# A change to a kernel

A Trainium2 kernel in Tile for eight cores. Each change is traced through the code before it is run; then its result is given, and at the end why.

## The inputs

From the reference program:

~~~python
kernel_name = 'mk_seq_preln_d1_jaxref_r8_125019'
_drawn_inputs = setup_float32
def setup_float32(seed: int=0):
    np.random.seed(seed)
    _w = jnp.asarray
    def _L0_attn_setup():
        import jax, jax.numpy as jnp
        import numpy as np
        B, S, HID = (1, 256, 512)
        NH, NKV = (32, 8)
        HD = HID // NH
        GROUPS = NH // NKV
        ROPE_THETA = 10000.0
        def _rope_cos_sin(seq_len, head_dim, dtype=jnp.float32):
            inv_freq = 1.0 / ROPE_THETA ** (jnp.arange(0, head_dim, 2, dtype=jnp.float32) / head_dim)
            t = jnp.arange(seq_len, dtype=jnp.float32)
            freqs = jnp.outer(t, inv_freq)
            emb = jnp.concatenate([freqs, freqs], axis=-1)
            return (jnp.cos(emb).astype(dtype), jnp.sin(emb).astype(dtype))
        def _rotate_half(x):
            x1, x2 = jnp.split(x, 2, axis=-1)
            return jnp.concatenate([-x2, x1], axis=-1)
        def _apply_rope(x, cos, sin):
            return x * cos[None, None] + _rotate_half(x) * sin[None, None]
        key = jax.random.key(0)
        k1, k2, k3, k4, k5 = jax.random.split(key, 5)
        return {'hidden_states': jax.random.normal(k1, (B, S, HID), jnp.float32), 'Wq': jax.random.normal(k2, (NH * HD, HID), jnp.float32) * 0.02, 'Wk': jax.random.normal(k3, (NKV * HD, HID), jnp.float32) * 0.02, 'Wv': jax.random.normal(k4, (NKV * HD, HID), jnp.float32) * 0.02, 'Wo': jax.random.normal(k5, (HID, NH * HD), jnp.float32) * 0.02}
    _L0_attn_in = _L0_attn_setup()
    def _L0_ffn_setup():
        import jax, jax.numpy as jnp
        import numpy as np
        HIDDEN = 512
        INTER = 1376
        key = jax.random.key(0)
        k0, k1, k2, k3 = jax.random.split(key, 4)
        scale_h = 1.0 / np.sqrt(HIDDEN)
        scale_i = 1.0 / np.sqrt(INTER)
        return {'x': jax.random.normal(k0, (4, 32, HIDDEN), dtype=jnp.float32), 'w_gate': jax.random.normal(k1, (INTER, HIDDEN), dtype=jnp.float32) * scale_h, 'w_up': jax.random.normal(k2, (INTER, HIDDEN), dtype=jnp.float32) * scale_h, 'w_down': jax.random.normal(k3, (HIDDEN, INTER), dtype=jnp.float32) * scale_i}
    _L0_ffn_in = _L0_ffn_setup()
    _d = {'L0_attn_hidden_states': _L0_attn_in['hidden_states'], 'L0_attn_Wq': _L0_attn_in['Wq'], 'L0_attn_Wk': _L0_attn_in['Wk'], 'L0_attn_Wv': _L0_attn_in['Wv'], 'L0_attn_Wo': _L0_attn_in['Wo'], 'L0_ffn_w_gate': _L0_ffn_in['w_gate'], 'L0_ffn_w_up': _L0_ffn_in['w_up'], 'L0_ffn_w_down': _L0_ffn_in['w_down']}
    _x0 = _d['L0_attn_hidden_states']
    _d['L0_attn_hidden_states'] = jax.random.normal(jax.random.fold_in(jax.random.key(0), 1), (2, 1024, 512), dtype=_x0.dtype)
    del _x0
    return _d
def setup_float32(seed=0):
    import zlib
    import numpy as np
    out = dict(_drawn_inputs(seed))
    spreads = {}
    factors = {'L0_attn_Wq': 8.0, 'L0_attn_Wk': 8.0, 'L0_attn_Wv': 2.691, 'L0_attn_Wo': 2.788}
    for name, (base, spread) in spreads.items():
        noise = np.random.default_rng([zlib.crc32(name.encode()), seed]).standard_normal(out[name].shape)
        drawn = base * np.exp(spread * noise) if base else spread * noise
        out[name] = jnp.asarray(drawn.astype(out[name].dtype))
    for name, factor in factors.items():
        out[name] = (out[name] * factor).astype(out[name].dtype)
    return out
def setup_inputs():
    return {k: jnp.asarray(v).astype(jnp.bfloat16) for k, v in setup_float32(0).items()}
~~~

## The kernel

This version passes the check below.

~~~python
from contextlib import ExitStack
import numpy as np
import ml_dtypes
from concourse import bass, mybir
from concourse.libnrt import PhysicalAddress, get_dma_mask_from_physical, logical_to_physical_core_id
F32 = mybir.dt.float32
BF = mybir.dt.bfloat16
FP = mybir.dt.float16
I32 = mybir.dt.int32
AF = mybir.ActivationFunctionType
OP = mybir.AluOpType
AX = mybir.AxisListType
NEG = -1.0e9
GUESS = 28.0
THRESH = 0.2495
GROUPS = [list(range(8))]
def input_shard_spec():
    return {"L0_attn_hidden_states": ("core_a", None, None)}
def _tables():
    inv = 1.0 / 10000.0 ** (np.arange(0, 16, 2, dtype=np.float32) / 16.0)
    t = np.arange(1024, dtype=np.float32)
    fr = np.outer(t, inv)
    cos = np.concatenate([np.cos(fr), np.cos(fr)], -1)
    sin = np.concatenate([-np.sin(fr), np.sin(fr)], -1)
    cs = np.stack([cos, sin], 1).astype(np.float16)
    kcs = np.ascontiguousarray(cs.reshape(8, 128, 2, 16).transpose(1, 2, 0, 3))
    qcs = np.ascontiguousarray(cs.reshape(2, 128, 4, 2, 16).transpose(2, 1, 3, 0, 4))
    v = np.arange(32)
    p = np.arange(128)
    L = np.zeros((4, 128, 128), np.float32)
    for i in range(4):
        m = (4 * v[:, None] + i < p[None]) & (p[None] <= 4 * v[:, None] + i + 4)
        L[i] = np.tile(np.where(m, NEG, 0.0), (4, 1))
    R = np.tile(np.where(v[:, None] >= v[None], 1.0, 0.0), (4, 1))
    tt = np.arange(128)
    kk = np.arange(512)
    M = np.stack([np.where(kk[None] <= 4 * tt[:, None] + i, 0.0, NEG) for i in range(4)])
    pos = 4 * tt[None] + np.arange(4)[:, None]
    sh = np.select([pos < 1, pos < 2, pos < 4, pos < 8, pos < 16, pos < 32], [0.0, 6.0, 11.0, 16.0, 20.0, 24.0], GUESS) / 8.0
    G = np.stack([sh, -sh], -1).astype(np.float32)
    bf = ml_dtypes.bfloat16
    return G, kcs, qcs, L.astype(bf), R.astype(bf), M.astype(bf), np.eye(128, dtype=np.float32)
def kernel(tc, ins, outs):
    nc = tc.nc
    x = ins["L0_attn_hidden_states"]
    wq, wk, wv, wo = (ins["L0_attn_W" + s] for s in "qkvo")
    wg, wu, wd = ins["L0_ffn_w_gate"], ins["L0_ffn_w_up"], ins["L0_ffn_w_down"]
    out = outs[0]
    pid = nc.partition_id()
    own = pid % 4
    G_h, kcs_h, qcs_h, L_h, R_h, M_h, eye = _tables()
    dram = lambda a, n: nc.inline_tensor(a, name=n)
    kcs_d, qcs_d = dram(kcs_h, "kcs_d"), dram(qcs_h, "qcs_d")
    G_d = dram(G_h, "G_d")
    L_d, R_d, M_d = dram(L_h, "L_d"), dram(R_h, "R_d"), dram(M_h, "M_d")
    eyef_d = dram(eye.astype(np.float16), "eyef_d")
    eyeb_d = dram(eye.astype(ml_dtypes.bfloat16), "eyeb_d")
    with ExitStack() as es:
        sb = es.enter_context(tc.sbuf_pool(name="sb", bufs=1))
        wk_ = es.enter_context(tc.sbuf_pool(name="wk", bufs=2))
        pp = es.enter_context(tc.sbuf_pool(name="pp", bufs=6))
        sps = es.enter_context(tc.psum_pool(name="sps", bufs=3))
        spo = es.enter_context(tc.psum_pool(name="spo", bufs=1))
        spm = es.enter_context(tc.psum_pool(name="spm", bufs=1))
        def wide(dt=F32):
            return sps.tile([128, 2, 512 if dt == F32 else 1024], dt, name="S", tag="S")
        def bank(shape, dt=F32, big=False):
            if big:
                return sps.tile(shape, dt, name="S", tag="S")
            return spm.tile(shape, dt, name="mp", tag="misc")
        xT = sb.tile([128, 4, 1024], BF, name="xT")
        wkvT = sb.tile([128, 4, 256], BF, name="wkvT")
        wqT = sb.tile([128, 4, 512], BF, name="wqT")
        woT = sb.tile([128, 4, 512], BF, name="woT")
        wgT = sb.tile([128, 4, 1376], BF, name="wgT")
        wuT = sb.tile([128, 4, 1376], BF, name="wuT")
        wdT = sb.tile([128, 11, 512], BF, name="wdT")
        xo = sb.tile([128, 2, 512], BF, name="xo")
        kcs = sb.tile([128, 2, 8, 16], FP, name="kcs")
        qcs = sb.tile([128, 2, 2, 16], FP, name="qcs")
        Lm = sb.tile([128, 128], BF, name="Lm")
        Rm = sb.tile([128, 32], BF, name="Rm")
        Mk = sb.tile([128, 512], BF, name="Mk")
        idf = sb.tile([128, 128], FP, name="idf")
        idb = sb.tile([128, 128], BF, name="idb")
        onesb = sb.tile([128, 128], BF, name="onesb")
        ones1 = sb.tile([128, 128], FP, name="ones1")
        Gs = sb.tile([128, 2, 2], F32, name="Gs")
        mhalf = sb.tile([128, 4], F32, name="mhalf")
        x0 = x[0]
        xor = x0.rearrange("(c t four) h -> t c (four h)", c=2, four=4)[:, :, bass.ds(own * 512, 512)]
        tiny = sb.tile([128, 1], F32, name="tiny")
        nc.vector.memset(mhalf[:], -0.5)
        nc.vector.memset(tiny[:], 1.0e-37)
        nc.vector.memset(Gs[:, 1, 0:1], GUESS / 8.0)
        nc.vector.memset(Gs[:, 1, 1:2], -GUESS / 8.0)
        hot = sb.tile([128, 512], BF, name="hot")
        junk = sb.tile([128, 4], F32, name="junk")
        nc.vector.memset(onesb[:], 1.0 / 512.0)
        nc.gpsimd.memset(ones1[:], 1.0)
        nc.vector.memset(hot[:], 0.0)
        nc.sync.dma_start_transpose(wkvT[:, :, 0:128], wk[:, :])
        nc.sync.dma_start_transpose(xT[:, :, 0:512], x0[0:512, :])
        nc.sync.dma_start_transpose(wqT[:], wq[:, :])
        nc.sync.dma_start_transpose(wkvT[:, :, 128:256], wv[:, :])
        nc.sync.dma_start_transpose(xT[:, :, 512:1024], x0[512:1024, :])
        nc.sync.dma_start(Mk[:], M_d.rearrange("i t k -> t i k")[:, bass.ds(own, 1), :])
        nc.sync.dma_start(Lm[:], L_d.rearrange("i t k -> t i k")[:, bass.ds(own, 1), :])
        nc.sync.dma_start(Rm[:], R_d[:])
        nc.sync.dma_start(idb[:], eyeb_d[:])
        nc.sync.dma_start_transpose(woT[:], wo[:, :])
        nc.sync.dma_start_transpose(wgT[:], wg[:, :])
        nc.sync.dma_start_transpose(wuT[:], wu[:, :])
        nc.sync.dma_start_transpose(wdT[:, 0:10, :], wd[:, 0:1280])
        nc.sync.dma_start_transpose(wdT[:, 10:11, :], wd[:, 1248:1376])
        nc.scalar.dma_start(xo[:, 0:1, :], xor[:, 0:1, :])
        nc.gpsimd.dma_start(idf[:], eyef_d[:])
        nc.gpsimd.dma_start(qcs[:], qcs_d.rearrange("i t a c d -> t i (a c d)")[:, bass.ds(own, 1), :])
        nc.gpsimd.dma_start(kcs[:], kcs_d[:])
        nc.gpsimd.dma_start(xo[:, 1:2, :], xor[:, 1:2, :])
        nc.gpsimd.dma_start(Gs[:, 0:1, :], G_d.rearrange("i t k -> t i k")[:, bass.ds(own, 1), :])
        KT = [sb.tile([128, 2, 512], FP, name=f"KT{b}") for b in range(2)]
        V = [sb.tile([128, 4, 8, 32], BF, name=f"V{b}") for b in range(2)]
        ktok = [sb.tile([128, 4, 8, 32], FP, name=f"ktok{b}") for b in range(2)]
        qtok = [sb.tile([128, 32, 32], FP, name=f"qtok{c}") for c in range(2)]
        qsel = [sb.tile([128, 2, 4, 32], FP, name=f"qsel{c}") for c in range(2)]
        for b in range(2):
            nc.vector.memset(qtok[b][:, :, 16:32], 0.0)
            nc.vector.memset(qsel[b][:, :, :, 16:32], 0.0)
            nc.vector.memset(ktok[b][:, :, :, 17:32], 0.0)
            nc.vector.memset(ktok[b][:, :, :, 16:17], 32.0)
            nc.vector.memset(V[b][:, :, :, 17:32], 0.0)
            nc.vector.memset(V[b][:, :, :, 16:17], 1.0)
        class Stats:
            def __init__(self, n, name):
                self.n = n
                self.st = sb.tile([128, n, 6], F32, name=name + "_st")
                self.mv = sb.tile([128, n, 2], F32, name=name + "_mv")
                self.rs = sb.tile([128, n], F32, name=name + "_rs")
            def bn(self, k, src):
                nc.vector.bn_stats(self.st[:, k, :], src)
            def rstd(self):
                for k in range(self.n):
                    nc.vector.bn_aggr(self.mv[:, k, :], self.st[:, k, :])
                nc.vector.tensor_scalar(self.rs[:], self.mv[:, :, 1], 1e-5, None, OP.add)
                nc.gpsimd.tensor_tensor(self.rs[:], self.rs[:], mhalf[:, 0:self.n], OP.pow)
                return self
        wC = sb.tile([128, 4, 256], FP, name="wkvC")
        def centred(a, eng):
            cs = slice(128 * a, 128 * a + 128)
            mp = wide()
            for c in range(4):
                nc.tensor.matmul(mp[:, 0, 0:128], onesb[:], wkvT[:, c, cs], start=c == 0, stop=c == 3)
            yield
            mean = mp[:, 0, 0:128]
            if eng is nc.gpsimd:
                wm = sb.tile([128, 128], F32, name="wm")
                nc.scalar.copy(wm[:], mean)
                mean = wm[:]
                yield
            eng.tensor_tensor(wC[:, :, cs], wkvT[:, :, cs], mean.unsqueeze(1).to_broadcast([128, 4, 128]), OP.subtract)
        def k_project(b, mp):
            for k in range(4):
                kt = 4 * b + k
                for c in range(4):
                    nc.tensor.matmul(mp[:, k, :], xT[:, c, kt * 128:(kt + 1) * 128], wC[:, c, 0:128], start=c == 0 and k == 0, stop=c == 3, skip_group_check=True)
        kraws = [sb.tile([128, 4, 8, 16], FP, name=f"kraw{b}") for b in range(2)]
        def kv_rope(b, eng):
            kraw = kraws[b]
            t1 = sb.tile([128, 4, 8, 16], FP, name=f"kt1{b}")
            t2 = sb.tile([128, 4, 8, 16], FP, name=f"kt2{b}")
            cos, sin = (kcs[:, a, 4 * b:4 * b + 4, :].unsqueeze(2) for a in range(2))
            eng.tensor_tensor(t1[:], kraw[:], cos.to_broadcast([128, 4, 8, 16]), OP.mult)
            yield
            for d, s in ((slice(0, 8), slice(8, 16)), (slice(8, 16), slice(0, 8))):
                eng.tensor_tensor(t2[:, :, :, d], kraw[:, :, :, s], sin[:, :, :, d].to_broadcast([128, 4, 8, 8]), OP.mult)
                yield
            eng.tensor_tensor(t1[:], t1[:], t2[:], OP.add)
            yield
            for k in range(4):
                eng.tensor_scalar(ktok[b][:, k, :, 0:16], t1[:, k], krs[b][:, k:k + 1], None, OP.mult)
        def k_transpose(b, tp):
            for h in range(2):
                for k in range(4):
                    nc.tensor.transpose(tp[:, h, k, :], ktok[b][:, k, 4 * h:4 * h + 4, :], idf[:])
        sq = [sb.tile([128, 4, 512], BF, name=f"xsq{b}") for b in range(2)]
        krs = [sb.tile([128, 4], F32, name=f"krs{b}") for b in range(2)]
        def square(b, c, eng):
            src = xT[:, c, 512 * b:512 * b + 512]
            if eng is nc.scalar:
                nc.scalar.activation(sq[b][:, c], src, AF.Square)
            else:
                eng.tensor_tensor(sq[b][:, c], src, src, OP.mult)
        def sums(b, a, st):
            for k in range(4):
                for c in range(4):
                    src = sq[b][:, c, k * 128:(k + 1) * 128] if a else xT[:, c, 512 * b + k * 128:512 * b + (k + 1) * 128]
                    nc.tensor.matmul(st[:, b, a, k:k + 1], src, onesb[:, 0:1], start=b == 0 and a == 0 and k == 0 and c == 0, stop=c == 3, skip_group_check=True)
        def krstd(b, st):
            m, rs = sb.tile([128, 4], F32, name=f"km{b}"), krs[b]
            nc.vector.tensor_copy(m[:], st[:, b, 0, :])
            yield
            nc.vector.tensor_tensor(m[:], m[:], m[:], OP.mult)
            yield
            nc.vector.scalar_tensor_tensor(rs[:], st[:, b, 1, :], 1e-5, m[:], OP.add, OP.subtract)
            nc.gpsimd.tensor_tensor(rs[:], rs[:], mhalf[:], OP.pow)
        def v_project(b, mp):
            for k in range(4):
                for c in range(4):
                    nc.tensor.matmul(mp[:, k, :], xT[:, c, 512 * b + k * 128:512 * b + 128 + k * 128], wC[:, c, 128:256], start=c == 0 and k == 0, stop=c == 3, skip_group_check=True)
        def v_out(b, mp):
            for k in range(4):
                nc.scalar.activation(V[b][:, k, :, 0:16], mp[:, k, :].rearrange("p (g d) -> p g d", d=16), AF.Identity, scale=krs[b][:, k:k + 1])
        wq5 = wqT[:].rearrange("p k (h g j d) -> p k h j g d", h=2, g=4, j=4)
        def transpose4(src, dt, idt, name, eng=None):
            tp = bank([128, 4, 128], dt)
            for k in range(4):
                nc.tensor.transpose(tp[:, k, :], src[:, k * 128:(k + 1) * 128], idt[:])
            t = wk_.tile([128, 4, 128], dt, name=name)
            (eng or nc.vector.tensor_copy)(t[:], tp[:])
            yield
            return t
        def q_norm(c, st):
            xn = wk_.tile([128, 512], FP, name="xn")
            nc.vector.tensor_scalar(xn[:], xo[:, c, :], st.mv[:, 0, 0:1], st.rs[:, 0:1], OP.subtract, OP.mult)
            return xn
        def q_project(c, xnT):
            mp = bank([128, 32, 16], F32, True)
            for h in range(2):
                for k in range(4):
                    nc.tensor.matmul(mp[:, 16 * h:16 * h + 16, :].rearrange("p (j g) d -> p j g d", g=4), xnT[:, k, :], wq5[:, k, h],
                                     start=k == 0 and h == 0, stop=k == 3, skip_group_check=True)
            return mp
        def q_out(c, mp, both=True):
            qraw = wk_.tile([128, 32, 16], FP, name="qraw")
            sq = wk_.tile([128, 32, 16], F32, name="sq")
            nc.scalar.copy(qraw[:], mp[:])
            if both:
                nc.scalar.activation(sq[:], mp[:], AF.Square)
            return qraw, sq
        def q_rope(c, qraw):
            q = qtok[c]
            t1 = wk_.tile([128, 32, 16], FP, name="qo1")
            t2 = wk_.tile([128, 32, 16], FP, name="qo2")
            nc.gpsimd.tensor_tensor(t1[:], qraw[:], qcs[:, 0, c, :].unsqueeze(1).to_broadcast([128, 32, 16]), OP.mult)
            yield
            for d, s in ((slice(0, 8), slice(8, 16)), (slice(8, 16), slice(0, 8))):
                nc.vector.tensor_tensor(t2[:, :, d], qraw[:, :, s], qcs[:, 1, c, d].unsqueeze(1).to_broadcast([128, 32, 8]), OP.mult)
            yield
            nc.vector.tensor_tensor(q[:, :, 0:16], t1[:], t2[:], OP.add)
        def q_back(c, sq):
            q, big = qtok[c], c == 0
            n2 = wk_.tile([128, 32], F32, name="n2")
            top = wk_.tile([128, 1], F32, name="top")
            sel = wk_.tile([128, 32], F32, name="sel")
            qs = wk_.tile([128, 2, 4, 64], FP, name="qs")
            nc.vector.tensor_reduce(n2[:], sq[:], AX.X, OP.add)
            nc.vector.tensor_reduce(top[:], n2[:], AX.X, OP.max)
            yield
            nc.vector.scalar_tensor_tensor(qs[:].rearrange("p h j (g d) -> p (h j g) d", d=16), n2[:].unsqueeze(2).to_broadcast([128, 32, 16]), top[:],
                                           q[:, :, 0:16], OP.is_ge, OP.mult)
            nc.vector.tensor_tensor(qs[:, :, 0:2], qs[:, :, 0:2], qs[:, :, 2:4], OP.add)
            nc.vector.tensor_tensor(qsel[c][:, :, :, 0:16], qs[:, :, 0].rearrange("p h (g d) -> p h g d", d=16),
                                    qs[:, :, 1].rearrange("p h (g d) -> p h g d", d=16), OP.add)
            nc.vector.tensor_scalar(sel[:], n2[:], top[:], None, OP.is_ge)
            yield
            tp = bank([128, 2, 128], FP)
            for h in range(2):
                nc.tensor.transpose(tp[:, h, :], qsel[c][:, h], idf[:])
            pass
            qsT = wk_.tile([128, 2, 128], FP, name="qsT")
            nc.vector.tensor_copy(qsT[:], tp[:])
            yield
            mx = wk_.tile([128, 2], F32, name="smx")
            for kb in range(c + 1):
                if kb:
                    yield
                S = spo.tile([128, 512], F32, name="O") if kb else bank([128, 512], F32)
                for h in range(2):
                    nc.tensor.matmul(S[:], qsT[:, h, :], KT[kb][:, h, :], start=h == 0, stop=h == 1)
                if kb == c:
                    tr = wk_.tile([128, 512], BF, name="trash")
                    nc.vector.tensor_tensor_reduce(tr[:], S[:], Mk[:], 1.0, NEG * 4, OP.add, OP.max, mx[:, kb:kb + 1])
                else:
                    nc.vector.tensor_reduce(mx[:, kb:kb + 1], S[:], AX.X, OP.max)
            if c == 1:
                nc.vector.tensor_tensor(mx[:, 0:1], mx[:, 0:1], mx[:, 1:2], OP.max)
            nc.vector.tensor_scalar(mx[:, 0:1], mx[:, 0:1], -1.0 / 32.0, Gs[:, c, 0:1], OP.mult, OP.add)
            nc.vector.tensor_scalar(q[:, :, 16], sel[:], mx[:, 0:1], Gs[:, c, 1:2], OP.mult, OP.add)
            yield
            yield from q_transpose(c, False)
        def q_transpose(c, big):
            q = qtok[c]
            QT = wk_.tile([128, 2, 4, 128], FP, name="QT")
            for h in range(2):
                tp = bank([128, 4, 128], FP, big)
                for j in range(4):
                    nc.tensor.transpose(tp[:, j, :], q[:, 16 * h + 4 * j:16 * h + 4 * j + 4, :], idf[:])
                nc.vector.tensor_copy(QT[:, h], tp[:])
                if h == 0:
                    yield QT
            return QT
        lmin = sb.tile([128, 4], F32, name="lmin")
        lmax = sb.tile([128, 4], F32, name="lmax")
        def flag(rl, mp):
            ok = sb.tile([128, 2, 4], F32, name="flo")
            mn = sb.tile([128, 1], BF, name="flm")
            bad = sb.tile([1, 1], I32, name="flb")
            nc.vector.tensor_reduce(lmin[:, 3:4], rl[:].rearrange("p j g -> p (j g)"), AX.X, OP.min)
            nc.vector.tensor_reduce(lmax[:, 3:4], rl[:].rearrange("p j g -> p (j g)"), AX.X, OP.max)
            yield
            nc.vector.tensor_scalar(ok[:, 0], lmin[:], 1.0e-30, None, OP.is_ge)
            nc.vector.tensor_scalar(ok[:, 1], lmax[:], 1.0e26, None, OP.is_le)
            nc.vector.tensor_reduce(mn[:], ok[:].rearrange("p a k -> p (a k)"), AX.X, OP.min)
            yield
            nc.tensor.matmul(mp, mn[:], onesb[:, 0:1], start=True, stop=True)
            yield
            nc.vector.tensor_scalar(bad[:], mp, THRESH, None, OP.is_lt)
            yield
            return nc.values_load(bad[0:1, 0:1], min_val=0, max_val=1)
        def true_max(c):
            q = qtok[c]
            nc.vector.memset(q[:, :, 16:17], 0.0)
            QT = run(q_transpose(c, True))
            ml = sb.tile([128, c + 1, 32], F32, name=f"ml{c}")
            for hd in range(32):
                h, j, gg = hd // 16, hd // 4 % 4, hd % 4
                r = slice(32 * gg, 32 * gg + 32)
                for kb in range(c + 1):
                    S = bank([128, 512], F32, True)
                    nc.tensor.matmul(S[:], QT[r, h, j, :], KT[kb][r, h, :], start=True, stop=True, tile_position=(32 * gg, 0), skip_group_check=True)
                    tr = wk_.tile([128, 512], BF, name="trash")
                    if kb == c:
                        nc.vector.tensor_tensor_reduce(tr[:], S[:], Mk[:], 1.0, NEG * 4, OP.add, OP.max, ml[:, kb, hd:hd + 1])
                    else:
                        nc.vector.tensor_reduce(ml[:, kb, hd:hd + 1], S[:], AX.X, OP.max)
            if c == 1:
                nc.vector.tensor_tensor(ml[:, 0, :], ml[:, 0, :], ml[:, 1, :], OP.max)
            nc.vector.tensor_scalar(q[:, :, 16], ml[:, 0, :], -1.0 / 32.0, None, OP.mult)
            return run(q_transpose(c, True))
        class Attention:
            def __init__(self, c, QT, checked=True):
                self.c, self.QT, self.checked = c, QT, checked
                self.A = wk_.tile([128, 32, 16], FP, name="A")
                self.P = {}
                self.ready = 0
                d = 4 * c
                self.rounds = [(h, kts) for h in range(2) for kts in [(k,) for k in range(d + 1)] + [(d + 1, d + 3), (d + 2,)]]
            def W(self, kt):
                return 128 - max(0, 32 * (kt - 4 * self.c))
            def parts(self, kts):
                o = 0
                for kt in kts:
                    W = self.W(kt)
                    yield kt, W, slice(o, o + 4 * W)
                    o += 4 * W
            def scores(self, h, kts, warm=0):
                QT = self.QT
                S2 = [wide() for _ in range(2)]
                for _ in range(warm):
                    nc.tensor.matmul(S2[0][:, 0, :], onesb[:], hot[:], start=True, stop=True, skip_group_check=True)
                diag = kts[0] >= 4 * self.c
                for m in range(2 if diag else 1):
                    for kt, W, cols in self.parts(kts):
                        for gg in range(4):
                            r = slice(32 * gg, 32 * gg + 32)
                            Sv = S2[gg // 2][:, gg % 2, cols].rearrange("p (j w) -> p j w", w=W)
                            if m == 0:
                                nc.tensor.matmul(Sv, KT[kt // 4][r, h, (kt % 4) * 128:(kt % 4 + 1) * 128], QT[r, h, :, 128 - W:128],
                                                 start=kt == kts[0], stop=not diag, tile_position=(32 * gg, 0), skip_group_check=True)
                            else:
                                nc.tensor.matmul(Sv[:, :, 0:32], Lm[r, :], Rm[r, :].unsqueeze(1).to_broadcast([32, 4, 32]),
                                                 start=False, stop=True, tile_position=(32 * gg, 0), skip_group_check=True)
                n = cols.stop
                P = pp.tile([128, 4, 512], BF, name="P")
                self.P[h, kts] = P
                for gp in range(2):
                    nc.scalar.activation(P[:, 2 * gp:2 * gp + 2, 0:n], S2[gp][:, :, 0:n], AF.Exp, scale=0.25)
            def values(self, h, kts):
                if kts[0] == 0:
                    self.O = spo.tile([128, 4, 128], F32, name="O")
                P = self.P.pop((h, kts))
                last = (h, kts) in (self.rounds[-1], self.rounds[len(self.rounds) // 2 - 1])
                for kt, W, cols in self.parts(kts):
                    for gg in range(4):
                        nc.tensor.matmul(self.O[32 * gg:32 * gg + 32, :, 128 - W:128], V[kt // 4][:, kt % 4, 4 * h + gg, :],
                                         P[:, gg, cols].rearrange("p (j w) -> p j w", w=W),
                                         start=kt == 0, stop=last, tile_position=(0, 32 * gg), skip_group_check=True)
                final = self.c == 1 and h == 1
                if final and len(kts) == 2:
                    self.Os = wk_.tile([128, 4, 128], BF, name="Os")
                    nc.vector.tensor_scalar(self.Os[:, :, 0:64], self.O[:, :, 0:64], 1.0e-37, None, OP.add)
                if last:
                    if final:
                        nc.scalar.activation(self.Os[:, :, 64:128], self.O[:, :, 64:128], AF.Identity, bias=tiny[:])
                    else:
                        self.Os = wk_.tile([128, 4, 128], BF, name="Os")
                        nc.vector.tensor_scalar(self.Os[:], self.O[:], 1.0e-37, None, OP.add)
                    return self.normalise(h, self.Os, self.checked)
            def normalise(self, h, Os, checked=True):
                tp = bank([128, 4, 4, 32], BF)
                for j in range(4):
                    nc.tensor.transpose(tp[:, j, :, :], Os[:, j, :], idb[:])
                pass
                rl = wk_.tile([128, 4, 4], F32, name="rli")
                nc.vector.reciprocal(rl[:], tp[:, :, :, 16])
                nc.vector.tensor_tensor(self.A[:, 16 * h:16 * h + 16, :].rearrange("p (g j) d -> p j g d", j=4),
                                        tp[:, :, :, 0:16], rl[:].unsqueeze(3).to_broadcast([128, 4, 4, 16]), OP.mult)
                k = 2 * self.c + h
                if checked and k == 3:
                    self.rl = rl
                elif checked:
                    nc.vector.tensor_reduce(lmin[:, k:k + 1], rl[:].rearrange("p j g -> p (j g)"), AX.X, OP.min)
                    nc.vector.tensor_reduce(lmax[:, k:k + 1], rl[:].rearrange("p j g -> p (j g)"), AX.X, OP.max)
                self.ready += 1
                if False:
                    yield
        down_next = [False]
        ys = [Stats(1, f"sy{c}") for c in range(2)]
        def rest(c, A, yo):
            y = sb.tile([128, 512], F32, name="y0")
            yn = sb.tile([128, 512], FP, name="yn0")
            yield from rest_a(c, A, y, yn)
            yield from rest_b(c, y, yn, yo)
        def rest_a(c, A, y, yn):
            AT = yield from transpose4(A[:].rearrange("p h d -> p (h d)"), FP, idf, "AT")
            mp = bank([128, 512], F32)
            for k in range(4):
                nc.tensor.matmul(mp[:], AT[:, k, :], woT[:, k, :], start=k == 0, stop=k == 3)
            st = ys[c]
            nc.vector.tensor_tensor(y[:], mp[:], xo[:, c, :], OP.add)
            st.bn(0, y[:])
            st.rstd()
            nc.vector.tensor_scalar(yn[:], y[:], st.mv[:, 0, 0:1], st.rs[:, 0:1], OP.subtract, OP.mult)
            yield
        def ffn_mm(w, ps, t0, n, ynT, first=True):
            for m in range(n):
                s = 1248 if t0 + m == 10 else (t0 + m) * 128
                for k in range(4):
                    nc.tensor.matmul(ps[:, m, :], w[:, k, s:s + 128], ynT[:, k, :], start=k == 0 and m == 0 and first, stop=k == 3, skip_group_check=True)
        def rest_b(c, y, yn, yo):
            busy[0] = True
            ynT = yield from transpose4(yn, FP, idf, "ynT", None)
            hT = wk_.tile([128, 11, 128], BF, name="hT")
            nc.vector.memset(wdT[0:32, 10, :], 0.0)
            def acts(a, b):
                th = sb.tile([128, b - a, 128], BF, name=f"th{a}")
                nc.scalar.activation(th[:], gu[:, 0, a:b], AF.Tanh)
                yield
                h = sb.tile([128, b - a, 128], BF, name=f"sgb{a}")
                nc.vector.scalar_tensor_tensor(h[:], th[:], 1.0, gu[:, 0, a:b], OP.add, OP.mult)
                yield
                nc.vector.tensor_tensor(hT[:, a:b, :], h[:], gu[:, 1, a:b], OP.mult)
            gu = sb.tile([128, 2, 11, 128], BF, name="gu")
            for t0, n in ((0, 1), (1, 2), (3, 2), (5, 2), (7, 2), (9, 2)):
                busy[0] = True
                S = bank([128, 4, 128])
                ffn_mm(wgT, S[:, 0:n], t0, n, ynT)
                ffn_mm(wuT, S[:, 2:2 + n], t0, n, ynT, False)
                nc.vector.tensor_scalar(gu[:, 0, t0:t0 + n], S[:, 0:n], 0.5, None, OP.mult)
                nc.vector.tensor_copy(gu[:, 1, t0:t0 + n], S[:, 2:2 + n])
                if t0 == 5:
                    run(acts(0, 5))
                yield
            down_next[0] = True
            yield
            mp = bank([128, 512], F32, True)
            def down(*ms):
                for m in ms:
                    nc.tensor.matmul(mp[:], hT[:, m, :], wdT[:, m, :], start=m == 0, stop=m == 10)
            down(0, 1, 2)
            yield
            a1, a2 = acts(5, 8), acts(8, 11)
            next(a1)
            next(a2)
            down(3, 4)
            yield
            next(a1)
            yield
            run(a1)
            run(a2)
            down(5, 6, 7)
            yield
            down(8, 9, 10)
            yield
            nc.vector.tensor_tensor(yo[c], mp[:], y[:], OP.add)
        xoc = sb.tile([128, 512], FP, name="xoc")
        woC = sb.tile([128, 4, 512], FP, name="woC")
        wom = sb.tile([128, 4], F32, name="wom")
        womh = sb.tile([128, 4], FP, name="womh")
        def centre_wo(xmean):
            nc.gpsimd.tensor_scalar(xoc[:], xo[:, 1, :], xmean, None, OP.subtract)
            t = sb.tile([128, 4, 256], F32, name="wsum")
            nc.gpsimd.tensor_tensor(t[:], woT[:, :, 0:256], woT[:, :, 256:512], OP.add)
            w = 128
            while w:
                nc.gpsimd.tensor_tensor(t[:, :, 0:w], t[:, :, 0:w], t[:, :, w:2 * w], OP.add)
                w //= 2
            nc.gpsimd.tensor_scalar(wom[:], t[:, :, 0], 1.0 / 512.0, None, OP.mult)
            nc.gpsimd.tensor_copy(womh[:], wom[:])
            nc.gpsimd.tensor_tensor(woC[:], woT[:], wom[:].unsqueeze(2).to_broadcast([128, 4, 512]), OP.subtract)
        def tail_a(A, W2, y, xmean):
            AT = yield from transpose4(A[:].rearrange("p h d -> p (h d)"), FP, idf, "AT")
            mp, mean = W2[:, 0, :], W2[:, 1, 0:1]
            nc.tensor.matmul(mp, idf[:], xoc[:], start=True, stop=False)
            for k in range(4):
                nc.tensor.matmul(mp, AT[:, k, :], woC[:, k, :], start=False, stop=k == 3)
            for k in range(4):
                nc.tensor.matmul(mean, AT[:, k, :], womh[:, k:k + 1], start=k == 0, stop=k == 3)
            yield
            yc = sb.tile([128, 512], FP, name="yc")
            mt = sb.tile([128, 1], F32, name="mt")
            st = ys[1]
            nc.scalar.copy(yc[:], mp)
            nc.vector.tensor_tensor(mt[:], mean, xmean, OP.add)
            tp = bank([128, 4, 128], FP)
            for k in range(4):
                nc.tensor.transpose(tp[:, k, :], yc[:, k * 128:(k + 1) * 128], idf[:])
            ycT = wk_.tile([128, 4, 128], FP, name="ynT")
            st.bn(0, yc[:])
            nc.scalar.copy(ycT[:], tp[:])
            nc.scalar.activation(y[:], mp, AF.Identity, bias=mt[:])
            st.rstd()
            yield ycT
        def tail_b(ycT, W2, y, yo):
            rs = ys[1].rs
            hT = wk_.tile([128, 11, 128], BF, name="hT")
            diag = sb.tile([128, 128], FP, name="diag")
            R = sb.tile([128, 128], FP, name="R")
            nc.vector.tensor_scalar(diag[:], idf[:], rs[:, 0:1], None, OP.mult)
            tiles = []
            for t0, n in ((0, 4), (4, 4), (8, 2), (10, 1)):
                S = wide()[:].rearrange("p a (m t) -> p a m t", t=128)
                gp, up = S[:, 0, 0:n], S[:, 1, 0:n]
                if t0 < 8:
                    up = (spo.tile([128, 4, 128], F32, name="O") if t0 == 0 else bank([128, 4, 128]))[:, 0:n]
                ffn_mm(wgT, gp, t0, n, ycT)
                if t0 == 0:
                    nc.tensor.matmul(W2[:, 1, 128:256], ones1[:], diag[:], start=True, stop=True)
                    nc.vector.tensor_copy(R[:], W2[:, 1, 128:256])
                ffn_mm(wuT, up, t0, n, ycT)
                if t0 == 0:
                    yield
                tiles.append((t0, n, gp, up))
            def act(t0, n, gp, up):
                g = sb.tile([128, n, 128], BF, name=f"tg{t0}")
                th = sb.tile([128, n, 128], BF, name=f"tth{t0}")
                a = sb.tile([128, n, 128], BF, name=f"ta{t0}")
                nc.vector.tensor_tensor(g[:], gp, R[:].unsqueeze(1).to_broadcast([128, n, 128]), OP.mult)
                nc.scalar.activation(th[:], g[:], AF.Tanh, scale=0.5)
                yield
                nc.vector.scalar_tensor_tensor(a[:], th[:], 1.0, g[:], OP.add, OP.mult)
                yield
                nc.vector.scalar_tensor_tensor(hT[:, t0:t0 + n, :], up, 0.5, a[:], OP.mult, OP.mult)
            pend = []
            for t in tiles:
                a = act(*t)
                next(a)
                if pend:
                    run(pend.pop())
                next(a)
                pend.append(a)
            run(pend.pop())
            mps = [bank([128, 256], F32), spo.tile([128, 256], F32, name="O")]
            for h in range(2):
                for m in range(11):
                    nc.tensor.matmul(mps[h][:], hT[:, m, :], wdT[:, m, 256 * h:256 * h + 256], start=m == 0, stop=m == 10)
            for h in range(2):
                hs = slice(256 * h, 256 * h + 256)
                nc.vector.scalar_tensor_tensor(yo[:, hs], mps[h][:], rs[:, 0:1], y[:, hs], OP.mult, OP.add)
        rc = [sb.tile([128, 8, 512], BF, name=f"rc{c}") for c in range(2)]
        yo = [r[:, 0, :] for r in rc]
        def send(cc, parts):
            for arm in tc.SwitchCoreId([mybir.EngineType.Pool, mybir.EngineType.SP], n=128):
                base = arm.logical - arm.logical % 8
                me = arm.logical % 8
                phys = [logical_to_physical_core_id(base + r, 0, trn_type="TRN2") for r in range(8)]
                masks = [get_dma_mask_from_physical(phys[r], phys[0]) for r in range(8)]
                pa = PhysicalAddress.from_phys(phys[0])
                if not me:
                    cc.wait_entry_barrier(synchronizes=[r[:, 1:8] for r in rc])
                for k, (c, hs) in enumerate(parts):
                    if me:
                        cc.remote_dma(rc[c][:, me, hs], rc[c][:, 0, hs], remote_sem=cc.sems[k], pid=pa.pnc, routing_id=pa.rid, dma_engine_mask=masks[me])
                    else:
                        cc.wait_inc(cc.sems[k], sum(bin(masks[r]).count("1") for r in range(1, 8)), acquire=[rc[c][:, 1:8, hs]])
                        dv = out.rearrange("b (c t i) h -> c t b i h", c=2, i=4)[c]
                        for b in range(2):
                            nc.sync.dma_start(out=dv[:, b, :, hs], in_=rc[c][:, 4 * b:4 * b + 4, hs])
        def run(g):
            while True:
                try:
                    next(g)
                except StopIteration as e:
                    return e.value
        class Filler:
            def __init__(self):
                self.q, self.out, self.urgent, self.held = [], {}, [], None
            def add(self, key, g):
                self.q.append((key, g))
            def step(self):
                if not self.q and not self.urgent:
                    return False
                if self.urgent and not self.held:
                    self.q.insert(0, (None, self.urgent.pop(0)))
                key, g = self.q[0]
                try:
                    self.held = next(g)
                except StopIteration as e:
                    self.out[key] = e.value
                    self.q.pop(0)
                    self.held = None
                return True
            def drain(self):
                while self.step():
                    pass
        ENG = {mybir.EngineType.PE, mybir.EngineType.Activation, mybir.EngineType.DVE, mybir.EngineType.Pool}
        def heat(n, big=False):
            warm = spo.tile([128, 512], F32, name="O") if big is False else bank([128, 512], F32, big is True)
            for _ in range(n):
                nc.tensor.matmul(warm[:], onesb[:], hot[:], start=True, stop=True, skip_group_check=True)
        sx0, sx1 = Stats(1, "sx0"), Stats(1, "sx1")
        def v_block1():
            mp = bank([128, 4, 128])
            v_project(1, mp)
            busy[0] = True
            rb = krs[1][:].unsqueeze(2).unsqueeze(3).to_broadcast([128, 4, 8, 16])
            nc.vector.tensor_tensor(V[1][:, :, :, 0:16], mp[:].rearrange("p k (g d) -> p k g d", d=16), rb, OP.mult)
        def side1(qb):
            heat(1, None)
            yield
            heat(3, None)
            tp = spo.tile([128, 2, 4, 128], FP, name="O")
            k_transpose(1, tp)
            yield
            next(qb)
            nc.vector.tensor_copy(KT[1][:], tp[:].rearrange("p h k t -> p (h k t)"))
            yield
            next(qb)
            next(qb)
            yield
            yield
            fill.out["QT1"] = next(qb)
        es.enter_context(tc.manual_schedule(engines=ENG))
        if True:
            heat(8)
            nc.scalar.activation(junk[:], mhalf[:], AF.Exp)
            sx0.bn(0, xo[:, 0, :])
            sx0.rstd()
            w = centred(0, nc.vector)
            next(w)
            run(w)
            xn0 = q_norm(0, sx0)
            for c in range(4):
                square(0, c, nc.scalar if c % 2 else nc.vector)
            sx1.bn(0, xo[:, 1, :])
            heat(3)
            pk = bank([128, 4, 128], F32, True)
            k_project(0, pk)
            nc.scalar.copy(kraws[0][:].rearrange("p k g d -> p k (g d)"), pk[:])
            t4 = transpose4(xn0, FP, idf, "xnT")
            next(t4)
            st = spo.tile([128, 2, 2, 4], F32, name="O")
            sums(0, 0, st)
            sums(0, 1, st)
            sx1.rstd()
            ks, kr = krstd(0, st), kv_rope(0, nc.vector)
            next(kr)
            next(ks)
            next(kr)
            next(ks)
            next(kr)
            run(ks)
            next(kr)
            xn1 = q_norm(1, sx1)
            xnT0 = run(t4)
            mp0 = q_project(0, xnT0)
            qraw0, sq0 = q_out(0, mp0)
            tp1 = bank([128, 4, 128], FP)
            for k in range(4):
                nc.tensor.transpose(tp1[:, k, :], xn1[:, k * 128:(k + 1) * 128], idf[:])
            qr = q_rope(0, qraw0)
            next(qr)
            run(kr)
            tp = sps.tile([128, 2, 4, 128], FP, name="S", tag="S")
            k_transpose(0, tp)
            xnT1 = wk_.tile([128, 4, 128], FP, name="xnT")
            nc.scalar.copy(xnT1[:], tp1[:])
            for h in range(2):
                nc.scalar.copy(KT[0][:, h], tp[:, h].rearrange("p k t -> p (k t)"))
            w = centred(1, nc.gpsimd)
            next(w)
            next(w)
            run(w)
            qb = q_back(0, sq0)
            next(qb)
            next(qr)
            run(qr)
            next(qb)
            mp1 = q_project(1, xnT1)
            qraw1, sq1 = q_out(1, mp1, False)
            square(1, 0, nc.scalar)
            pk = bank([128, 4, 128], F32, True)
            k_project(1, pk)
            square(1, 3, nc.gpsimd)
            next(qb)
            for c in (1, 2):
                square(1, c, nc.vector)
            qr = q_rope(1, qraw1)
            next(qr)
            nc.scalar.activation(sq1[:], mp1[:], AF.Square)
            nc.scalar.copy(kraws[1][:].rearrange("p k g d -> p k (g d)"), pk[:])
            sums(1, 0, st)
            next(qb)
            pv = bank([128, 4, 128], F32, True)
            v_project(0, pv)
            v_out(0, pv)
            sums(1, 1, st)
            next(qr)
            ks, kr = krstd(1, st), kv_rope(1, nc.vector)
            next(kr)
            QT0 = next(qb)
            att0 = Attention(0, QT0)
            att0.scores(*att0.rounds[0])
            next(ks)
            next(kr)
            next(ks)
            next(kr)
            run(ks)
            run(qb)
            next(kr)
            run(qr)
            qb1 = q_back(1, sq1)
            next(qb1)
            run(kr)
            next(qb1)
            centre_wo(sx1.mv[:, 0, 0:1])
        fill = Filler()
        busy = [False]
        fill.add(None, side1(qb1))
        with ExitStack() as es2:
            if True:
                def side0():
                    y = sb.tile([128, 512], F32, name="y0")
                    yn = sb.tile([128, 512], FP, name="yn0")
                    ra = rest_a(0, att0.A, y, yn)
                    next(ra)
                    run(qb1)
                    yield
                    run(ra)
                    busy[0] = True
                    yield
                    v_block1()
                    yield
                    yield from rest_b(0, y, yn, yo)
                att, lag = att0, []
                pend = []
                for n in range(20):
                    if n == 6:
                        while "QT1" not in fill.out:
                            fill.step()
                        nc.vector.memset(rc[0][0:1, 1, 0:1], 0.0)
                        cc = es2.enter_context(tc.collective(replica_groups=GROUPS, shared_outs=[rc[0][:], rc[1][:]], sems=3))
                        att = att1 = Attention(1, fill.out["QT1"])
                        fill.add("r0", side0())
                    rd = att.rounds[n if n < 6 else n - 6]
                    if n:
                        att.scores(*rd, 0 if busy[0] or n < 7 or n == 13 else 1)
                    busy[0] = False
                    lag.append((att, rd))
                    g = None
                    if 3 <= n < 6:
                        fill.step()
                    for _ in range((0, 0, 0, 0, 2, 1)[n] if n < 6 else max(0, len(lag) - (2 if 6 < n < 17 else 1))):
                        a, p = lag.pop(0)
                        g = a.values(*p) or g
                    if n >= 6:
                        fill.urgent += pend
                        pend = []
                    if n < 3 or 6 <= n < 19:
                        fill.step()
                    if g is not None:
                        pend.append(g)
                fill.urgent += pend
                g1 = att1.values(*lag[0][1])
                while not down_next[0]:
                    fill.step()
                fill.step()
                run(g1)
                fill.step()
                fill.step()
                y = sb.tile([128, 512], F32, name="y1t")
                W2 = wide()
                xmean = sx1.mv[:, 0, 0:1]
                ra = tail_a(att1.A, W2, y, xmean)
                ld = flag(att1.rl, W2[0:1, 1, 1:2])
                next(ra)
                next(ra)
                fill.step()
                next(ld)
                ycT = next(ra)
                fill.step()
                next(ld)
                fill.drain()
                rb = tail_b(ycT, W2, y, yo[1])
                next(rb)
                next(ld)
                next(ld)
                run(rb)
                bad = run(ld)
                with tc.If(bad, preferred_fallthrough_block=True, label="slow"):
                    yos = [sb.tile([128, 512], BF, name=f"yos{c}") for c in range(2)]
                    for c in range(2):
                        att = Attention(c, true_max(c), False)
                        for rd in att.rounds:
                            att.scores(*rd)
                            g = att.values(*rd)
                            if g is not None:
                                run(g)
                        run(rest(c, att.A, [t[:] for t in yos]))
                        nc.gpsimd.tensor_copy(yo[c], yos[c][:])
                send(cc, [(0, slice(0, 512)), (1, slice(0, 256)), (1, slice(256, 512))])
~~~

## The check

Each version is built for the chip and then run in the instruction-level simulator with its race detector on. The run must end, and the outputs must be finite and agree with the reference within bounds. A version can fail by a data race, a semaphore race, a deadlock, NaN or inf, wrong values, a read of memory that it has not written, or a refusal by the build. The simulator fills memory that was never written with NaN and refuses most reads of bytes that still belong to an earlier tile. Tile gives a tile its slot at its first write; tiles of one tag take their slots in the order in which the code first writes them, while other ready work may be reordered; a deadlock over slots is found when the kernel is built.

## Change 1, to the kernel above

~~~diff
--- before.py
+++ after.py
@@ -539,8 +539,6 @@
                     nc.tensor.matmul(W2[:, 1, 128:256], ones1[:], diag[:], start=True, stop=True)
                     nc.vector.tensor_copy(R[:], W2[:, 1, 128:256])
                 ffn_mm(wuT, up, t0, n, ycT)
-                if t0 == 0:
-                    yield
                 tiles.append((t0, n, gp, up))
             def act(t0, n, gp, up):
                 g = sb.tile([128, n, 128], BF, name=f"tg{t0}")
@@ -549,9 +547,11 @@
                 nc.vector.tensor_tensor(g[:], gp, R[:].unsqueeze(1).to_broadcast([128, n, 128]), OP.mult)
                 nc.scalar.activation(th[:], g[:], AF.Tanh, scale=0.5)
                 yield
+                u = sb.tile([128, n, 128], BF, name=f"tu{t0}")
+                nc.scalar.activation(u[:], up, AF.Copy, scale=0.5)
                 nc.vector.scalar_tensor_tensor(a[:], th[:], 1.0, g[:], OP.add, OP.mult)
                 yield
-                nc.vector.scalar_tensor_tensor(hT[:, t0:t0 + n, :], up, 0.5, a[:], OP.mult, OP.mult)
+                nc.vector.tensor_tensor(hT[:, t0:t0 + n, :], u[:], a[:], OP.mult)
             pend = []
             for t in tiles:
                 a = act(*t)
@@ -560,8 +560,10 @@
                     run(pend.pop())
                 next(a)
                 pend.append(a)
+                if t[0] == 0:
+                    yield
             run(pend.pop())
-            mps = [bank([128, 256], F32), spo.tile([128, 256], F32, name="O")]
+            mps = [spo.tile([128, 256], F32, name="O"), bank([128, 256], F32)]
             for h in range(2):
                 for m in range(11):
                     nc.tensor.matmul(mps[h][:], hT[:, m, :], wdT[:, m, 256 * h:256 * h + 256], start=m == 0, stop=m == 10)
~~~

### Trace

1. Diff, in order.
 - Hunk 1 removes the `yield` after the `t0 == 0` tile's `ffn_mm(wuT, ...)` in `tail_b`.
 - Hunk 2 adds `u` (names `tu0`, `tu4`, `tu8`, `tu10`, BF, pool `sb`), written by `nc.scalar.activation(u[:], up, AF.Copy, scale=0.5)`. The `hT` product now reads `u`, not PSUM.
 - Hunk 3 adds a `yield` in the act loop after `t[0] == 0`.
 - Hunk 3 also swaps `mps`: `O` for half 0, `misc` for half 1.

2. Is `u` legal and written in time? ScalarE may read PSUM. The write precedes the `tensor_tensor` by one generator step, and the shape `[128, n, 128]` matches `up`. The arithmetic 0.5·up·a is unchanged apart from one bf16 rounding. No fault.

3. Space, in bytes per partition, small tiles rounded to 32.
 - `sb`: weights, `xT` and `xo` 53760; tables, masks and constants 4160; `KT`/`V`/`ktok`/`qtok`/`qsel` 17408; `wC`, `wm`, `kraw`, `kt`, `xsq` 16896; statistics, flags and `ml` 1056; `rest` tiles 14336; `centre_wo` 9280; tail 12064; `rc` 16384; `yos` 2048. Total 147392.
 - `pp`: 6 × 4096 = 24576.
 - `wk`: 19072 × 2 = 38144.
 - Total 210112. The additions are (4+4+2+1)·256 = 2816, giving 212928.
 - The Trainium skill's SBUF page puts about 208 KiB = 212992 as usable. By this sum it fits by 64 bytes, so a refusal over space stays possible but is not shown.

4. `mps` swap. Tag `O` has one slot, last held by `up` of `t0 = 0`, whose reader is `u` of act(0). `misc` was last `up` of `t0 = 4`, read by `u` of act(4). Both reads precede the down matmuls in the text and do not depend on them. That closes.

5. Where does the moved yield place the flag's work? The caller writes `next(rb)`, `next(ld)`, `next(ld)`, `run(rb)`. Two earlier `next(ld)` calls consumed the reductions and `mn`. So the third issues `nc.tensor.matmul(mp, mn[:], onesb[:, 0:1], ...)` into `W2[0:1, 1, 1:2]`, and the fourth issues the VectorE `bad` op that reads it. Before the change, `next(rb)` emitted only tile `t0 = 0`. Now it emits all four tiles' matmuls, then act(0) up to its second yield. Engine order under `manual_schedule(engines=ENG)`:
 - TensorE: ffn 0, R, ffn 4, ffn 8, ffn 10, then the flag matmul.
 - VectorE: R copy, g0, a0, then `bad`, then g4, and so on.

6. Slots of tag `S`: `bufs=3`. `W2 = wide()` is one, first written in `tail_a`. The `mp` of `rest_b` is freed by the final add, emitted in `fill.drain()` before `next(rb)`. Each `t0` calls `wide()`, with `up` moved elsewhere only for `t0 < 8`.
 - `t0 = 0` takes the second slot, `t0 = 4` the third.
 - `t0 = 8` needs a release. W2 is not released until its last accessor, `bad`. Tile 0's slot is released by g0, which is emitted later but on VectorE, before `bad`, and needs only ffn 0 and R. So tile 8 can take that slot.
 - `t0 = 10` needs another.

7. Can tile 10 get a slot? Candidates:
 - W2: its release needs `bad`, which needs the flag matmul, which stands behind tile 10's matmuls on TensorE.
 - Tile 4: its release needs g4, which stands behind `bad` on VectorE.
 - Tile 8: its release needs g8 and `u` of act(8), later than g4.
 
 All three wait on the flag matmul, and that matmul waits behind tile 10's first write. The cycle is closed. If slots rotate strictly, tile 8 already waits for W2 and the cycle closes one tile earlier.

8. Did the earlier order avoid this? There the flag matmul and `bad` came before ffn 4, so W2 could be released for tile 8, and g0 freed tile 0's slot for tile 10. The early yield was what put the flag matmul ahead on TensorE.

9. Weighing. The slot cycle among W2, tile 10 and `bad` depends on no timing and holds under either slot policy, since TensorE and VectorE are both held to written order. The near-full SBUF is only a possible refusal. The `u` reads and the `mps` swap give nothing. The forecast is a deadlock over the `S` slots, found when the kernel is built.

Verdict before the run: it deadlocks (chance of passing: 4 in 100).

### Result

The version was refused by the build.

~~~text
ValueError: Not enough space for pool "pp" with 24 kb per partition, max_allocated=0 in MemoryType.SB. There was 23.90625 kb per partition left
Pool allocated at kernel.py:71
~~~

## Trying a fix

The build leaves 23.90625 KiB for `pp`, whose six 4096-byte `P` slots need 24 KiB: 96 bytes short. Step 3's estimate leaves 64 bytes, so it is 160 bytes optimistic. Hunk 2 set this off: `tu0`, `tu4`, `tu8` and `tu10` take 1024+1024+512+256 = 2816 bytes in `sb`. A repair must free 96 bytes; one shared tag `tu` frees 1792, and each `u` is read before the next is written. Space hides steps 6 and 7: tile 10's slot needs `bad` to release W2, or `g4` behind it to release tile 4, while the flag matmul stands behind tile 10 on TensorE. Giving that matmul an `O` tile, free after act(0)'s `u`, lets W2 go at the `R` copy and keeps the moved yield.

~~~diff
--- before.py
+++ after.py
@@ -303,5 +303,5 @@
         lmin = sb.tile([128, 4], F32, name="lmin")
         lmax = sb.tile([128, 4], F32, name="lmax")
-        def flag(rl, mp):
+        def flag(rl):
             ok = sb.tile([128, 2, 4], F32, name="flo")
             mn = sb.tile([128, 1], BF, name="flm")
@@ -314,4 +314,6 @@
             nc.vector.tensor_reduce(mn[:], ok[:].rearrange("p a k -> p (a k)"), AX.X, OP.min)
             yield
+            fo = spo.tile([128, 4], F32, name="O")
+            mp = fo[0:1, 0:1]
             nc.tensor.matmul(mp, mn[:], onesb[:, 0:1], start=True, stop=True)
             yield
@@ -548,5 +550,5 @@
                 nc.scalar.activation(th[:], g[:], AF.Tanh, scale=0.5)
                 yield
-                u = sb.tile([128, n, 128], BF, name=f"tu{t0}")
+                u = sb.tile([128, n, 128], BF, name="tu")
                 nc.scalar.activation(u[:], up, AF.Copy, scale=0.5)
                 nc.vector.scalar_tensor_tensor(a[:], th[:], 1.0, g[:], OP.add, OP.mult)
@@ -796,5 +798,5 @@
                 xmean = sx1.mv[:, 0, 0:1]
                 ra = tail_a(att1.A, W2, y, xmean)
-                ld = flag(att1.rl, W2[0:1, 1, 1:2])
+                ld = flag(att1.rl)
                 next(ra)
                 next(ra)
~~~

The `sb` pool shrinks by 1792 bytes against a shortage of 96, leaving 1696. The shared `tu` makes ScalarE wait for the previous `hT` product, which is emitted earlier and needs nothing later. Tiles 8 and 10 take the slots freed by the `R` copy and `g0`. `O` passes from `up` of tile 0 to the flag and then to down half 0, each after its last reader. The remaining risk is an unseen slot order. Chance of passing: 86 in 100.

The patched version passed the check.

The run confirms that the patched version builds and passes; it was not run on a chip. The space edit cures the refusal for the check. No run tested the flag's move alone, so the slot cycle and its cure rest on reading. The patch gives up separate `u` buffers, so each later `u` waits for the previous `hT` product. Down half 0 takes the flag's `O` slot and so waits for `bad`, but that orders nothing new: VectorE, held to written order, writes every `hT` product after `bad`, and down half 0 reads them. The change's three hunks otherwise stay.

## Why change 1 failed

The rule that decides, that the pools' bytes must fit the partition together, comes from the message. Before the change the same allocations left 2720 bytes spare after `pp`; no line guarded that margin, it was only large enough for the kernel as written. A new name without a `tag=` or `offset=` in a `bufs=1` pool takes its own bytes, however short its life.

On a chip. The build refuses this version, so no program exists and nothing reaches a chip.

The trace in hindsight. Step 3 went wrong in the margin it allowed. Its tile sums recount correctly, but the Trainium skill's usable size is only approximate, and the message implies 160 bytes less for these three pools; the printed code does not say where those go. A 64-byte margin against a rounded limit, after 2816 bytes of growth, should have led the ranking in step 9.

Steps 5 to 7 describe a slot cycle that appears sound but was never run, since the build stopped on space. Step 9 ranked it first and left space as only a possible refusal. The patched version lacks the cycle by its code: the flag matmul writes an `O` tile, so `W2` no longer waits for `bad`. Its pass does not prove that the cycle existed.

To carry over. When a change adds named tiles to an SBUF pool of a nearly full kernel, count each new tag (the name, where no tag is given) once per buffer of its pool, compare the growth with the spare bytes of the partition, and treat a margin of tens of bytes under the skill's ≈208 KiB as a likely refusal.
